# A change to a kernel

A Trainium2 kernel in raw Bass. Each change is traced through the code before it is run; then its result is given, and at the end why.

## The inputs

The reference program's inputs, by name, type and shape:

~~~text
L0_attn_x: float32 [2, 512, 256]
L0_attn_Wq: float32 [256, 256]
L0_attn_bq: float32 [256]
L0_attn_Wk: float32 [256, 256]
L0_attn_bk: float32 [256]
L0_attn_Wv: float32 [256, 256]
L0_attn_bv: float32 [256]
L0_ffn_gate_w: float32 [64, 256]
L0_ffn_w_gate_up: float32 [64, 352, 256]
L0_ffn_w_down: float32 [64, 256, 176]
L0_ffn_ws_gate_up: float32 [704, 256]
L0_ffn_ws_down: float32 [256, 352]
~~~

## The kernel

This version passes the check below. Parts that the changes do not touch are left out, as marked.

~~~python
from contextlib import ExitStack
import concourse.bass as bass
from concourse import mybir
P = 128
T, H = 1024, 256
NC = T // P
E, TOPK, F = 64, 6, 176
FS = 352
HEADS, D = 8, 32
HG = P // D
NG = H // P
SEQ_CHUNKS = 4
ROW = H + E
EXTRA = 2
TILES = E + EXTRA
RING = 16
TILE_BITS = 7
# ... lines 18 to 30 stand in the diff
C32W = _at
C32_LATE = C32["hmask"][0]
LATE = 4
AHEAD = 8
FIRST_LOADS = 12
# ... lines 36 to 40 left out
for _n, _w in (("tri", P), ("ones", P), ("place", 240), ("tok", NC * E), ("tokc", NC)):
# ... lines 42 to 44 left out
def build(nc, x, wq, wkv, bq, bkv, gate, sgu, sdn, w1, w2, c32, c16, out):
    f32, f16, i32 = mybir.dt.float32, mybir.dt.float16, mybir.dt.int32
    ALU = mybir.AluOpType
# ... lines 48 to 54 stand in the diff
        def sem(name):
            return ctx.enter_context(nc.semaphore(name))
        k32 = sb("k32", [P, C32W])
        k16 = sb("k16", [P, C16W], f16)
        def c_32(n):
            return k32[:, C32[n][0]:C32[n][1]]
        def c_16(n):
            return k16[:, C16[n][0]:C16[n][1]]
        ident = c_32("ident")
        def slab(name, words):
            return sb(name, [P, words])
        def view(s, at, *dims, dt=f32):
            n = 1
            for d in dims:
                n *= d
            v = s[:, at:at + n * mybir.dt.size(dt) // 4]
            if dt != f32:
                v = v.bitcast(dt)
            names = "abcd"[:len(dims)]
            return v.rearrange(f"p ({' '.join(names)}) -> p {' '.join(names)}", **dict(zip(names, dims)))
        tab_slab = slab("tab_slab", NC * ROW)
        tab = view(tab_slab, 0, NC, ROW)
        x_again = view(tab_slab, 0, NC, H)
        x_slab = slab("x_slab", NC * H)
        x_sb = view(x_slab, 0, NC, H)
        qT = view(x_slab, 0, NG, T)
        xnT = sb("xnT", [P, NG, T])
        stats = sb("stats", [P, NC, 6])
        mv = sb("mv", [P, NC, 2])
        rs = sb("rs", [P, 4, NC])
        gate_sb = sb("gate_sb", [P, NG, E])
        wq_sb = sb("wq_sb", [P, NG, H])
        wkv_sb = sb("wkv_sb", [P, NG, 2 * H])
        bq_sb = sb("bq_sb", [P, NG])
        bkv_sb = sb("bkv_sb", [P, 2 * H])
        sdn_sb = sb("sdn_sb", [P, 3, H])
        LG = NC * (E + 2)
        NE = NC * E
        route = slab("route", 2 * LG + 2 * NE)
        lg = view(route, 0, NC, E + 2)
# ... lines 95 to 98 left out
        digits = slab("digits", AHEAD * ROW)
        qT_lo = view(digits, 0, NG, T)
        lo_i = view(digits, 0, NE, dt=i32)
        hi_i = view(digits, NE, NE, dt=i32)
# ... lines 103 to 108 stand in the diff
        rank_f = sb("rank_f", [P, NE])
        top8 = sb("top8", [P, NC, 8])
        neg_max = sb("neg_max", [P, NC])
        sm = sb("sm", [P, 4, NC])
        chosen = sb("chosen", [P, NC, E], f16)
# ... lines 114 to 122 stand in the diff
        ov_i = sb("ov_i", [P, E], i32)
        ov_n = sb("ov_n", [1, 1], i32)
        ov_e = sb("ov_e", [1, EXTRA], i32)
# ... lines 126 to 131 left out
        ov_idx = sb("ov_idx", [P, 2], i32)
        ov_t = sb("ov_t", [P, 2])
        ov_comb = sb("ov_comb", [P, E])
        with nc.sbuf_tensor("w1_ring", [P, RING * W1C], f32) as ring:
            w1_sb = view(ring, 0, RING, W1C)
        with nc.sbuf_tensor("first_slots", [P, FIRST_LOADS * W1C], f32), \
                nc.sbuf_tensor("xn_hi", [P, NG, T], f32) as xn_hi, nc.sbuf_tensor("xn_lo0", [P, T], f32) as xn_lo0:
# ... lines 139 to 142 left out
        qbd_hi, qbd_lo = sb("qbd_hi", [P, 2, HG, P]), sb("qbd_lo", [P, 2, HG, P])
# ... lines 144 to 146 left out
        with nc.sbuf_tensor("first_w2_slots", [P, FIRST_LOADS * H], f32), \
                nc.sbuf_tensor("wkv_lo", [P, NG, 2 * H], f32) as wkv_lo:
            pass
        w2_slab = slab("w2_slab", RING * H)
        w2_sb = view(w2_slab, 0, RING, H)[0:F2]
        ks = view(w2_slab, 0, NC, H)
# ... lines 153 to 159 stand in the diff
        wkv_hi = xT_both.rearrange("p (k a) h -> p k (a h)", k=NG)
        sdn_lo = xT_both[:, 0:3, :]
        sg = sb("sg", [P, 2, F])
        act = sb("act", [P, 2, 2 * P])
# ... lines 164 to 177 stand in the diff
        sgu_sb = sb("sgu_sb", [P, NG, 2 * FS])
        res = sb("res", [P, 2, H])
        ps = [ctx.enter_context(nc.psum_tensor(f"ps{b}", [P, 512], f32)) for b in range(8)]
        x_in = [sem(f"x_in{n}") for n in range(4)]
# ... lines 182 to 189 left out
        w_in = [sem(f"w_in{s}") for s in range(RING)]
        dve_step = sem("dve_step")
        pool_step = sem("pool_step")
# ... lines 193 to 203 left out
        zero_ready = sem("zero_ready")
        xhi_ready, wkv_hi_ready, xlo_ready, wkv_lo_ready = (
            sem("xhi_ready"), sem("wkv_hi_ready"), sem("xlo_ready"), sem("wkv_lo_ready"))
# ... lines 207 to 241 stand in the diff
            return ap.unsqueeze(2).to_broadcast(shape)
# ... lines 243 to 245 left out
        def fetched_at(k):
# ... lines 247 to 252 stand in the diff
            for n in range(4):
                sp.dma_start(x_sb[:, 2 * n:2 * n + 2, :], x_v[:, 2 * n:2 * n + 2, :]).then_inc(x_in[n], 16)
            sp.dma_start(k32[:, 0:P], c32[:, 0:P]).then_inc(ident_in, 16)
            sp.dma_start(gate_sb[:], gate).then_inc(gate_in, 16)
            sp.dma_start(wq_sb[:], wq).then_inc(wq_in, 16)
# ... lines 258 to 260 left out
            sp.dma_start(wkv_sb[:], wkv).then_inc(wkv_in, 16)
            sp.dma_start(k32[:, P:C32_LATE], c32[:, P:C32_LATE]).then_inc(c32_in, 16)
            def load_expert(slot, e):
                sp.dma_start(w1_sb[:, slot, :], w1[e, :, :]).then_inc(w_in[slot], 16)
                sp.dma_start(w2_sb[:, slot, :], w2[e, :, :]).then_inc(w_in[slot], 16)
            for s in range(RING):
                if s == FIRST_LOADS:
                    sp.wait_ge(rows_in[1], 16)
                    sp.wait_ge(kv_ps, NC)
# ... lines 270 to 302 stand in the diff
                with sp.Fori(0, n_ov) as j:
                    sp.wait_ge(y_ps, j + TILES)
                    sp.sem_inc(sp_waited, 1)
                    sp.wait_ge(ov_expert_ready, j + (EXTRA + 1))
                    sp.sem_inc(sp_waited, 1)
                    e = sp.value_load(ov_e[0:1, 0:1], min_val=0, max_val=E - 1)
                    sp.dma_start(w1_sb[:, 0, :], w1[bass.ds(e, 1), :, :].rearrange("a p c -> p (a c)"))\
# ... lines 310 to 319 stand in the diff
            for k in range(2):
                sp.wait_ge(out_done[k], 16 * (NC // 2))
        @block.gpsimd
        def _(pool):
            nc.gpsimd.memset(zero[:], 0.0).then_inc(zero_ready, 1)
            nc.gpsimd.memset(silu_try[:], 0.0).then_inc(silu_zero, 1)
# ... lines 326 to 335 stand in the diff
                G.tensor_tensor(rr(xn_lo[k][:]), xnT[:, k, :], xn_hi[:, k, :], ALU.subtract).then_inc(xlo_ready, 1)
            pool.wait_ge(wkv_hi_ready, 1)
            G.tensor_tensor(rr(wkv_lo[:]), wkv_sb[:], wkv_hi, ALU.subtract).then_inc(wkv_lo_ready, 1)
            pool.wait_ge(chosen_ready, 1)
            pool.wait_ge(ex_ready, NC)
            G.tensor_tensor(exm[:], ex[:], chosen[:], ALU.mult).then_inc(exm_ready, 1)
# ... lines 342 to 348 left out
            G.tensor_tensor(tab[:, :, H:ROW], exm[:], bc(sm[:, 3, :], [P, NC, E]), ALU.mult).then_inc(comb_ready, 1)
# ... lines 350 to 352 left out
            nc.gpsimd.memset(rows[:], 0.0).then_inc(zero_ready, 1)
            pool.wait_ge(zero_ready, 2)
            pool.wait_ge(table_out, 32)
            def gather(r):
                pool.indirect_dma_start(
# ... lines 358 to 367 stand in the diff
            def fetch(t, k):
# ... lines 369 to 389 stand in the diff
                with pool.Fori(0, n_ov) as j:
                    pool.wait_ge(ov_idx_ready, j + 1)
                    pool.sem_inc(pool_waited, 1)
                    pool.indirect_dma_start(
                        out=rows[:, 0, :], out_offset=None, in_=table,
# ... lines 395 to 405 stand in the diff
            for g in range(NG):
                ins = G.tensor_tensor(qT_lo[:, g, :], qT[:, g, :], q_round[:, g, :], ALU.subtract)
                ins.then_inc(q_low, 1)
            pool.wait_ge(sdn_hi_ready, 2)
            G.tensor_tensor(rr(sdn_lo[:, 0:2, :]), sdn_sb[:, 0:2, :], sdn_hi[:, 0:2, :], ALU.subtract)\
                .then_inc(sdn_lo_ready, 1)
            last = FS - 2 * P
            G.tensor_tensor(rr(sdn_lo[0:last, 2, :]), sdn_sb[0:last, 2, :], sdn_hi[0:last, 2, :], ALU.subtract)\
# ... lines 414 to 449 stand in the diff
            nc.scalar.activation(rs[:, 1, :], rs[:, 0, :], ACT.Sqrt).then_inc(std_ready, 1)
            for n in range(2):
                act_e.wait_ge(xnT_ps, n + 1)
                nc.scalar.copy(xnT[:, 0, n * 512:(n + 1) * 512], ps[n][:]).then_inc(xnT_a, 1)
            for k, ready in enumerate((xnT_a, xnT_v)):
                act_e.wait_ge(ready, 2)
                nc.scalar.copy(rr(xn_hi[:, k, :]), xnT[:, k, :]).then_inc(xhi_ready, 1)
            act_e.wait_ge(wkv_in, 16)
            nc.scalar.copy(rr(wkv_hi), wkv_sb[:]).then_inc(wkv_hi_ready, 1)
# ... lines 459 to 474 left out
            def split_w(i, k):
                t = i * RING + k
                act_e.wait_ge(w_in[k % RING], i * 32 + 32 * (k // RING + 1))
                if not (isinstance(t, int) and t < 4):
                    act_e.wait_ge(gu_ps, t - 3)
                nc.scalar.copy(rr(w_hi[:, k % 4, :]), w1_sb[:, k % RING, 0:4 * F]).then_inc(whi_sb, 1)
            def evac_xT(t, k):
# ... lines 482 to 484 left out
                nc.scalar.copy(rr(xT[:, k % 2, :]), ps[k % 2][:, 0:H]).then_inc(xT_sb, 1)
# ... lines 486 to 490 left out
            def evac_aT(t, k):
                act_e.wait_ge(aT_ps, t + 1)
                if not (isinstance(t, int) and t < 2):
                    act_e.wait_ge(y_ps, t - 1)
                nc.scalar.copy(aT[:, k % 2, :], ps[4 + k % 2][:, 0:2 * P]).then_inc(aT_sb, 1)
# ... lines 496 to 503 stand in the diff
                if c == NC - 3:
# ... lines 505 to 532 left out
            n_ov = act_e.value_load(ov_n[0:1, 0:1], min_val=0, max_val=E - 1)
            with act_e.If(n_ov > 0):
                with act_e.Fori(0, n_ov) as j:
                    act_e.wait_ge(ov_w_in, j * 32 + 32)
                    nc.scalar.copy(rr(w_hi[:, 0, :]), w1_sb[:, 0, 0:4 * F]).then_inc(whi_sb, 1)
                    act_e.wait_ge(xT_ps, j + (TILES + 1))
                    nc.scalar.copy(rr(xT[:, 0, :]), ps[0][:, 0:H]).then_inc(xT_sb, 1)
                    act_e.wait_ge(gu_ps, j + (TILES + 1))
                    nc.scalar.activation(sg[:, 0, :], ps[2][:, 0:F], ACT.Silu).then_inc(sg_sb, 1)
# ... lines 542 to 548 stand in the diff
            act_e.wait_ge(shared_in, 64)
            last = FS - 2 * P
            nc.scalar.copy(rr(sdn_hi[:, 0:2, :]), sdn_sb[:, 0:2, :]).then_inc(sdn_hi_ready, 1)
            nc.scalar.copy(rr(sdn_hi[0:last, 2, :]), sdn_sb[0:last, 2, :]).then_inc(sdn_hi_ready, 1)
# ... lines 553 to 557 left out
            def q_high_heads(u):
                c, g = u // 2, u % 2
                if u >= 2:
                    act_e.wait_ge(s_ps, u - 1)
# ... lines 562 to 564 left out
                ins.then_inc(qhi_sb, 1)
# ... lines 566 to 588 left out
        def _(dve):
            step = [0]
            def link(ins):
                step[0] += 1
                ins.then_inc(dve_step, 1)
                dve.wait_ge(dve_step, step[0])
# ... lines 595 to 625 left out
            V.memset(top8[:, :, TOPK:8], BIG).then_inc(shifted_ready, 1)
# ... lines 627 to 630 left out
            V.tensor_tensor(chosen[:], lg[:, :, 0:E], lgm[:, :, 0:E], ALU.not_equal).then_inc(chosen_ready, 1)
# ... lines 632 to 649 left out
            V.tensor_tensor(sm[:, 3, :], sm[:, 3, :], sm[:, 2, :], ALU.mult).then_inc(share_ready, 1)
            for a in range(16 - LO_POOL):
                ins = V.tensor_scalar(lo_hot[:, :, a, :], lo_h.rearrange("p (n e) -> p n e", e=8), float(a), None,
                                      ALU.is_equal)
            ins.then_inc(hot_ready, 1)
            dve.wait_ge(c32_in, 16)
            dve.wait_ge(diag_ps, 1)
# ... lines 657 to 668 stand in the diff
            link(V.tensor_scalar(ov_i[:], ps[6][:, 0:E], -1.0, 0.0, ALU.add, ALU.max))
            link(V.tensor_scalar(ov_i[:], ov_i[:], TILE_BITS, None, ALU.arith_shift_right))
            link(V.tensor_copy(ov[:, 0, :], ov_i[:]))
            link(V.tensor_tensor_scan(ov[:, 1, :], ov_ones[:], ov[:, 0, :], 0.0, ALU.mult, ALU.add))
            V.tensor_scalar(ov_n[:], ov[0:1, 1, E - 1:E], float(-EXTRA), 0.0, ALU.add, ALU.max).then_inc(ov_ready, 1)
            V.tensor_tensor(ov[:, 2, :], ov[:, 1, :], ov[:, 0, :], ALU.subtract).then_inc(counts_read, 1)
            dve.wait_ge(counts_read, 1)
            def gate_up(t, k, comb):
# ... lines 677 to 679 left out
                V.scalar_tensor_tensor(act[:, k % 2, 0:F], ps[2 + k % 2][:, F:2 * F], comb, sg[:, k % 2, :],
                                       ALU.mult, ALU.mult).then_inc(act_sb, 1)
            def w_low(t, k):
# ... lines 683 to 685 left out
                V.tensor_tensor(rr(w_lo[:, k % 2, :]), w1_sb[:, k % RING, 0:4 * F], w_hi[:, k % 4, :],
                                ALU.subtract).then_inc(wlo_sb, 1)
# ... lines 688 to 691 left out
            def extra_expert(n, chained):
# ... lines 693 to 695 left out
                chained(V.tensor_tensor(ov[:, 3, :], ov_one[:, n, :], c_32("iota_e"), ALU.mult))
                chained(V.tensor_reduce(ov_s[:, 0:1], ov[:, 3, :], AX, ALU.add))
                V.tensor_copy(ov_e[:, n:n + 1], ov_s[0:1, 0:1]).then_inc(ov_expert_ready, 1)
# ... lines 699 to 705 left out
            def extra_select(n, chained):
                chained(V.tensor_tensor(ov_sel[:], rank_f[:].rearrange("p (c e) -> p c e", e=E),
                                        ov_one[:, n, :].unsqueeze(1).to_broadcast([P, NC, E]), ALU.mult))
            def extra_place(n, chained):
# ... lines 710 to 713 left out
                return V.tensor_tensor(ov_hot[:, part, :], c_32("iota_s").unsqueeze(1).to_broadcast(shape),
                                       bc(ov_adj[:, part], shape), ALU.is_equal)
            def extra_hot(n, chained):
                hot_half(0)
            def extra_hot_rest(n, chained):
                hot_half(1).then_inc(ov_hot_ready, 1)
            def extra_weight(r, n, chained):
                chained(V.tensor_tensor(ov_comb[:], rows[:, r, H:ROW], ov_one[:, n, :], ALU.mult))
                chained(V.tensor_reduce(ov_s[:, 4:5], ov_comb[:], AX, ALU.add))
# ... lines 723 to 729 stand in the diff
            dve.wait_ge(act_zero, 1)
# ... lines 731 to 733 left out
            def expert_dve(t, k, first=False, last=False):
# ... lines 735 to 737 left out
                if last and k >= RING - 1:
                    if k < RING + EXTRA - 1:
                        j = k - (RING - 1)
                        dve.wait_ge(sg_sb, E + j + 1)
                        extra_weight((k + 1) % AHEAD, j, link)
                        gate_up(E + j, k + 1, ov_s[:, 4:5])
                else:
# ... lines 745 to 760 stand in the diff
                piece(n, link)
# ... lines 762 to 764 left out
            for k in range(4, RING + EXTRA):
                if k - 1 in LISTED:
                    dve.wait_ge(y_sb, E - RING + k - 1)
# ... lines 768 to 772 left out
            n_ov = dve.value_load(ov_n[0:1, 0:1], min_val=0, max_val=E - 1)
            def ov_body(j):
# ... lines 775 to 781 left out
                dve.wait_ge(ov_list_ps, j + (EXTRA + 1))
# ... lines 783 to 789 stand in the diff
                dve.wait_ge(ov_rows_in, j * 16 + 16)
                extra_weight(0, 0, olink)
                w_low(j + TILES, 0)
                x_low(j + TILES, 0)
                dve.wait_ge(sg_sb, j + (TILES + 1))
                V.scalar_tensor_tensor(act[:, 0, 0:F], ps[2][:, F:2 * F], ov_s[:, 4:5], sg[:, 0, :],
                                       ALU.mult, ALU.mult).then_inc(act_sb, 1)
                assert count[0] == OV_LINKS, count
            OV_LINKS = 14
            with dve.If(n_ov > 0):
# ... lines 800 to 805 stand in the diff
            dve.wait_ge(q_sb, 4)
            dve.wait_ge(y_ps, n_ov + TILES)
# ... lines 808 to 810 left out
            for n in range(6):
# ... lines 812 to 819 stand in the diff
                                ALU.mult).then_inc(prod_sb, 1)
                if n < 2:
                    for f in extra[4 + 2 * n:6 + 2 * n]:
                        f()
                    if n == 1:
                        dve.wait_ge(kvb_ready, NC)
                        for c in range(NC):
                            V.tensor_tensor(ks[:, c, :], kv[:, c, 0:H], c_32("kscale"), ALU.mult).then_inc(ks_ready, 1)
                elif n in (3, 4):
                    dve.wait_ge(q_low, NG)
                    half = n - 3
                    for g in range(NG):
                        dve.wait_ge(kT_a, NG * half + g + 1)
                        part = slice(half * 512, (half + 1) * 512)
# ... lines 834 to 844 stand in the diff
                dve.wait_ge(s_ps, u + 1)
                if u >= 2:
# ... lines 847 to 860 stand in the diff
                    dve.wait_ge(st_ps, n_state)
                    if m == 0:
                        V.tensor_tensor(state[:, 0, g, :], ps[6 + n_state % 2][:, 0:P], c_32("bdmask"), ALU.mult)\
                            .then_inc(st_sb, 1)
                    else:
                        dve.wait_ge(st_sb, n_state - 1)
# ... lines 867 to 877 stand in the diff
            pe.wait_ge(zero_ready, 1)
            for _ in range(WARM_UP):
                mm(ps[7][:, 0:H], zero[:, 0:P], zero[:], start=True, stop=True)
# ... lines 881 to 1018 left out
            n_ov = pe.value_load(ov_n[0:1, 0:1], min_val=0, max_val=E - 1)
            with pe.If(n_ov > 0):
                with pe.Fori(0, n_ov) as j:
                    t = j + TILES
                    pe.wait_ge(y_sb, t)
                    pe.wait_ge(ov_hot_ready, j + (EXTRA + 1))
# ... lines 1025 to 1030 left out
            for m in range(6):
                n, f = m // 3, m % 3
                fw = P if f < 2 else FS - 2 * P
                if m in (3, 4):
                    if m == 3:
                        pe.wait_ge(kvb_ready, NC)
                        pe.wait_ge(y_sb, n_ov + TILES)
# ... lines 1038 to 1045 left out
                else:
                    pe.wait_ge(y_sb, TILES)
# ... lines 1048 to 1052 left out
            def scores(u):
                c, g = u // 2, u % 2
                if u >= 2:
                    pe.wait_ge(p_sb, u - 1)
# ... lines 1057 to 1063 stand in the diff
                             rr(b[:, u % 2, :, :].rearrange("p h i -> p (h i)")), start=(n == 0), stop=(n == 2))
                ins.then_inc(s_ps, 1)
# ... lines 1066 to 1071 left out
            for u in range(2 * NC):
# ... lines 1073 to 1082 left out
                if g == 0:
# ... lines 1084 to 1087 left out
                    if c >= 2:
                        pe.wait_ge(res_sb, c - 1)
# ... lines 1090 to 1103 left out
                ins.then_inc(o_ps, 1)
def _constants():
# ... lines 1106 to 1108 left out
    g = (np.float32(1.0) - np.exp2(betas).astype(np.float32)).astype(np.float64)
    a = {}
    a["ident"] = np.eye(P)
# ... lines 1112 to 1117 stand in the diff
    a["gc"] = g[head] ** P
    a["bdmask"] = (p[:, None] // D == p[None, :] // D)
    a["kscale"] = g[np.arange(H)[None, :] // D] ** (P - 1 - p)[:, None]
# ... lines 1121 to 1164 left out
~~~

## The check

Each version is built for the chip and then run in the instruction-level simulator with its race detector on. The run must end, and the outputs must be finite and agree with the reference within bounds. A version can fail by a data race, a semaphore race, a deadlock, NaN or inf, wrong values, a read of memory that it has not written, or a refusal by the build. The simulator fills memory that was never written with NaN and refuses most reads of bytes that still belong to an earlier tile. The race detector takes semaphore waits and drains, with what follows from them, as order. Queue order serves between TensorE's matmuls and transposes, except in the row-tile case below; on another engine it does not order a compute instruction's write after an earlier compute instruction's read, whatever the distance. It also counts as data races, when nothing orders them, two engines on one PSUM bank and 32-partition quadrant, reads included; two matmuls from different row tiles of one tiling mode into one bank and quadrant; and two Pool instructions in which different Q7 cores both read or both write the same 16 partitions, the cores being counted from each operand's start partition. A wait on an engine's compute instruction covers its earlier compute instructions. Most reads of SBUF or PSUM bytes last written under another tensor's name are refused, padding included.

## Change 1, to the kernel above

~~~diff
--- before.py
+++ after.py
@@ -18,13 +18,15 @@
 F1 = P
 F2 = F - F1
 W1C = 2 * 2 * F + H
-ACC_ROWS = T + P
+RESID_ROWS = T + P
+Y_BUFS = 4
 BIG = 3.0e38
 UNCHOSEN = 4096.0
 SKIP = 4096
+SUM_CHUNKS = 4
 C32 = {}
 _at = 0
-for _n, _w in (("ident", P), ("mask8", 8), ("padrow", 1), ("iota_e", E), ("iota_s", P), ("hmask", HG),
+for _n, _w in (("ident", P), ("mask8", 8), ("padrow", 1), ("iota_e", E), ("slot_e", E), ("slot_x", E), ("iota_s", P), ("hmask", HG),
                ("gc", NG), ("bdmask", P), ("kscale", H), ("qscale", NG * P), ("decay", HEADS * P)):
     C32[_n] = (_at, _at + _w)
     _at += _w
@@ -48,7 +50,8 @@
     ACT = mybir.ActivationFunctionType
     AX = mybir.AxisListType.X
     table = nc.dram_tensor("table", [T, ROW], f32, kind="Internal").ap()
-    acc = [nc.dram_tensor(f"acc{k}", [ACC_ROWS, H], f32, kind="Internal").ap() for k in range(2)]
+    routed = nc.dram_tensor("routed", [(TILES + 1) * P, H], f32, kind="Internal").ap()
+    resid = nc.dram_tensor("resid", [RESID_ROWS, H], f32, kind="Internal").ap()
     with ExitStack() as ctx:
         def sb(name, shape, dt=f32):
             return ctx.enter_context(nc.sbuf_tensor(name, shape, dt))
@@ -103,6 +106,7 @@
         lo_h = view(digits, 2 * NE, NE, dt=f16)
         hi_h = view(digits, 2 * NE + NE // 2, NE, dt=f16)
         ov_sel = view(route, NE, NC, E)
+        key = view(route, 0, NC, E)
         ov_hot = view(route, 2 * NE, NC, P, dt=f16)
         state = view(route, 0, 2, NG, P)
         st_t = view(route, 3 * NE, P)
@@ -114,9 +118,11 @@
         zero = sb("zero", [P, H])
         silu_try = sb("silu_try", [P, 1])
         diag = sb("diag", [P, 8, 8, 8], f16)
-        slot_t = sb("slot_t", [P, 2, E])
+        slot_t = sb("slot_t", [P, E])
         gidx = sb("gidx", [P, TILES], i32)
-        sidx = sb("sidx", [P, TILES], i32)
+        key_move = sb("key_move", [P, E])
+        key_top = sb("key_top", [P, NC, 8])
+        key_idx = sb("key_idx", [P, NC * 8], i32)
         ov = sb("ov", [P, 4, E])
         ov_one = sb("ov_one", [P, EXTRA, E])
         ov_ones = sb("ov_ones", [P, E])
@@ -153,7 +159,6 @@
         stmp = view(w2_slab, NC * H, 2, 512)
         pT = view(w2_slab, NC * H + 1024, 2, HG * P)
         gcol = sb("gcol", [P, AHEAD], i32)
-        scol = sb("scol", [P, 8], i32)
         rows = view(digits, 0, AHEAD, ROW)
         xT_both = sb("xT_both", [P, 4, H])
         xT, xT_lo = xT_both[:, 0:2, :], xT_both[:, 2:4, :]
@@ -164,14 +169,15 @@
         aT = sb("aT", [P, 2, 2 * P])
         with nc.sbuf_tensor("xn_lo1", [P, T], f32) as xn_lo1:
             xn_lo = (xn_lo0, xn_lo1)
-        y = sb("y", [P, 4, H])
+        y = sb("y", [P, Y_BUFS, H])
         sprod = y.rearrange("p (a b) h -> p a (b h)", a=2)
         kv = sb("kv", [P, NC, 2 * H])
         with nc.sbuf_tensor("one_hots", [P, 24 * NE // 2], f32) as hots:
             lo_hot = view(hots, 0, NC * 8, 16, 8, dt=f16)
             hi_hot = view(hots, 16 * NE // 2, 8, NC, E, dt=f16)
-        with nc.sbuf_tensor("routed_sums", [P, 2 * NC * H], f32) as sums:
-            acc_sb = [view(sums, 0, NC, H), view(sums, NC * H, NC, H)]
+        with nc.sbuf_tensor("token_rows", [P, SUM_CHUNKS * TOPK * H], f32) as parts:
+            part_sb = view(parts, 0, SUM_CHUNKS * TOPK, H)
+        total = aT
         w_split = slab("w_split", 6 * 4 * F)
         w_hi = view(w_split, 0, 4, 4 * F)
         w_lo = view(w_split, 4 * 4 * F, 2, 4 * F)
@@ -207,35 +213,38 @@
         q_ps, q_sb = sem("q_ps"), sem("q_sb")
         kv_ps, kv_sb = sem("kv_ps"), sem("kv_sb")
         rows_in = [sem(f"rows_in{r}") for r in range(AHEAD)]
-        gcol_ready, scol_ready = sem("gcol_ready"), sem("scol_ready")
+        gcol_ready = sem("gcol_ready")
         xT_ps, xT_sb, xlo_sb = sem("xT_ps"), sem("xT_sb"), sem("xlo_sb")
         whi_sb, wlo_sb = sem("whi_sb"), sem("wlo_sb")
         gu_ps, sg_sb, act_sb = sem("gu_ps"), sem("sg_sb"), sem("act_sb")
         aT_ps, aT_sb = sem("aT_ps"), sem("aT_sb")
         y_ps, y_sb = sem("y_ps"), sem("y_sb")
-        acc_done = [sem("acc_done0"), sem("acc_done1")]
+        y_out = [sem(f"y_out{b}") for b in range(Y_BUFS)]
+        resid_done, zero_row_out, keys_ready = sem("resid_done"), sem("zero_row_out"), sem("keys_ready")
+        parts_in = [sem(f"parts_in{n}") for n in range(SUM_CHUNKS)]
+        parts_read = sem("parts_read")
         act_zero, silu_zero = sem("act_zero"), sem("silu_zero")
         ov_hot_ready, ov_list_ps, ov_idx_ready, ov_expert_ready = (
             sem("ov_hot_ready"), sem("ov_list_ps"), sem("ov_idx_ready"), sem("ov_expert_ready"))
         ov_rows_in, ov_w_in = sem("ov_rows_in"), sem("ov_w_in")
         late_in = sem("late_in")
-        acc_in, x_again_in = sem("acc_in"), sem("x_again_in")
+        x_again_in = sem("x_again_in")
         sgu_ps, stmp_sb = sem("sgu_ps"), sem("stmp_sb")
         kvb_ready, qs_ready, ks_ready = sem("kvb_ready"), sem("qs_ready"), sem("ks_ready")
         prod_sb, shi_sb, slo_sb = sem("prod_sb"), sem("shi_sb"), sem("slo_sb")
         q_rounded, q_low, sdn_hi_ready, sdn_lo_ready = (
             sem("q_rounded"), sem("q_low"), sem("sdn_hi_ready"), sem("sdn_lo_ready"))
-        qhi_sb, qlo_sb = sem("qhi_sb"), sem("qlo_sb")
+        qhi_sb, qlo_dve, qlo_pool = sem("qhi_sb"), sem("qlo_dve"), sem("qlo_pool")
         kT_ps, kT_a, kT_v = sem("kT_ps"), sem("kT_a"), sem("kT_v")
         s_ps, p_sb = sem("s_ps"), sem("p_sb")
         o_ps, st_ps, st_sb = sem("o_ps"), sem("st_ps"), sem("st_sb")
-        xab_ready, res_sb = sem("xab_ready"), sem("res_sb")
+        res_sb = sem("res_sb")
         out_done = [sem("out_done0"), sem("out_done1")]
         sp_waited, pool_waited = sem("sp_waited"), sem("pool_waited")
         x_v = x.rearrange("(c p) h -> p c h", p=P)
         out_v = out.rearrange("(c p) h -> p c h", p=P)
+        resid_v = resid[0:T, :].rearrange("(c p) h -> p c h", p=P)
         table_v = table.rearrange("(c p) h -> p c h", p=P)
-        acc_v = [a.rearrange("(c p) h -> p c h", p=P) for a in acc]
         def rr(ap):
             return ap.bitcast(mybir.dt.float32r)
         def bc(ap, shape):
@@ -247,6 +256,8 @@
             if k < RING - AHEAD:
                 return k
             return k - LATE if RING - AHEAD <= k - LATE < RING + EXTRA - AHEAD else None
+        def y_stores(b):
+            return 16 * len(range(b, TILES, Y_BUFS))
         block = ctx.enter_context(nc.Block())
         @block.sync
         def _(sp):
@@ -270,33 +281,40 @@
                 if s >= PACE:
                     sp.wait_ge(w_in[s - PACE], 32)
                 load_expert(s, s)
+            sp.dma_start(resid[0:T, :].rearrange("(c p) h -> p c h", p=P), x_v).then_inc(resid_done, 16)
+            sp.dma_start(resid[T:RESID_ROWS, :], x[0:P, :]).then_inc(resid_done, 16)
+            sp.dma_start(routed[TILES * P:(TILES + 1) * P, :], zero[:]).then_inc(zero_row_out, 16)
+            def store_tile(t, k, row):
+                sp.wait_ge(y_sb, t + 1)
+                sp.sem_inc(sp_waited, 1)
+                sp.dma_start(row, y[:, k % Y_BUFS, :]).then_inc(y_out[k % Y_BUFS], 16)
             with sp.Fori(0, E // RING - 1) as i:
                 for s in range(RING):
-                    sp.wait_ge(y_ps, i * RING + (s + 1))
-                    sp.sem_inc(sp_waited, 1)
+                    store_tile(i * RING + s, s, routed[bass.ds((i * RING + s) * P, P), :])
                     sp.wait_ge(w_in[(s - LOOP_PACE) % RING], i * 32 + (64 if s >= LOOP_PACE else 32))
                     e = i * RING + (RING + s)
                     sp.dma_start(w1_sb[:, s, :], w1[bass.ds(e, 1), :, :].rearrange("a p c -> p (a c)"))\
                         .then_inc(w_in[s], 16)
                     sp.dma_start(w2_sb[:, s, :], w2[bass.ds(e, 1), :, :].rearrange("a p c -> p (a c)"))\
                         .then_inc(w_in[s], 16)
-            for j in range(EXTRA):
-                sp.wait_ge(y_ps, E - RING + j + 1)
-                sp.wait_ge(ov_expert_ready, j + 1)
-                e = sp.value_load(ov_e[0:1, j:j + 1], min_val=0, max_val=E - 1)
-                sp.dma_start(w1_sb[:, j, :], w1[bass.ds(e, 1), :, :].rearrange("a p c -> p (a c)"))\
-                    .then_inc(w_in[j], 16)
-                sp.dma_start(w2_sb[:, j, :], w2[bass.ds(e, 1), :, :].rearrange("a p c -> p (a c)"))\
-                    .then_inc(w_in[j], 16)
             late = [(sdn_sb[:, 0:2, :], sdn[0:2 * P, :].rearrange("(c p) h -> p c h", p=P), shared_in),
                     (sdn_sb[0:FS - 2 * P, 2, :], sdn[2 * P:FS, :], shared_in)]
             late += [(sgu_sb[:, n, :], sgu[:, n, :], shared_in) for n in range(NG)]
             half = (C32_LATE + C32W) // 2
             late += [(k32[:, lo:hi], c32[:, lo:hi], late_in) for lo, hi in ((C32_LATE, half), (half, C32W))]
-            late += [(x_again[:, 4 * n:4 * n + 4, :], x_v[:, 4 * n:4 * n + 4, :], x_again_in) for n in range(2)]
-            for n, (dst, src, done) in enumerate(late):
-                sp.wait_ge(y_ps, E - RING + EXTRA + n + 1)
-                sp.dma_start(dst, src).then_inc(done, 16)
+            for n in range(RING + EXTRA):
+                t = E - RING + n
+                store_tile(t, t, routed[t * P:(t + 1) * P, :])
+                if n < EXTRA:
+                    sp.wait_ge(ov_expert_ready, n + 1)
+                    e = sp.value_load(ov_e[0:1, n:n + 1], min_val=0, max_val=E - 1)
+                    sp.dma_start(w1_sb[:, n, :], w1[bass.ds(e, 1), :, :].rearrange("a p c -> p (a c)"))\
+                        .then_inc(w_in[n], 16)
+                    sp.dma_start(w2_sb[:, n, :], w2[bass.ds(e, 1), :, :].rearrange("a p c -> p (a c)"))\
+                        .then_inc(w_in[n], 16)
+                elif n - EXTRA < len(late):
+                    dst, src, done = late[n - EXTRA]
+                    sp.dma_start(dst, src).then_inc(done, 16)
             sp.wait_ge(ov_ready, 1)
             n_ov = sp.value_load(ov_n[0:1, 0:1], min_val=0, max_val=E - 1)
             with sp.If(n_ov > 0):
@@ -310,10 +328,10 @@
                         .then_inc(ov_w_in, 16)
                     sp.dma_start(w2_sb[:, 0, :], w2[bass.ds(e, 1), :, :].rearrange("a p c -> p (a c)"))\
                         .then_inc(ov_w_in, 16)
-            sp.wait_ge(acc_done[0], n_ov * 16 + 16 * (TILES // 2 + 1))
-            sp.wait_ge(acc_done[1], 16 * (TILES // 2 + 1))
-            for k in range(2):
-                sp.dma_start(acc_sb[k], acc_v[k][:, 0:NC, :]).then_inc(acc_in, 16)
+            sp.wait_ge(resid_done, n_ov * 16 + 32)
+            sp.sem_inc(sp_waited, 1)
+            for n in range(2):
+                sp.dma_start(x_again[:, 4 * n:4 * n + 4, :], resid_v[:, 4 * n:4 * n + 4, :]).then_inc(x_again_in, 16)
             for c in range(NC):
                 sp.wait_ge(res_sb, c + 1)
                 sp.dma_start(out_v[:, c, :], res[:, c % 2, :]).then_inc(out_done[c % 2], 16)
@@ -326,10 +344,6 @@
             nc.gpsimd.memset(act[:], 0.0).then_inc(act_zero, 1)
             pool.wait_ge(xn_ready, NC)
             pool.dma_start(table_v[:, :, 0:H], tab[:, :, 0:H]).then_inc(table_out, 16)
-            pool.wait_ge(zero_ready, 1)
-            for k in range(2):
-                pool.dma_start(acc_v[k], zero[:].unsqueeze(1).to_broadcast([P, ACC_ROWS // P, H]))\
-                    .then_inc(acc_done[k], 16)
             G = nc.gpsimd
             for k in range(NG):
                 pool.wait_ge(xhi_ready, k + 1)
@@ -358,10 +372,14 @@
                     out=rows[:, r, :], out_offset=None, in_=table,
                     in_offset=bass.IndirectOffsetOnAxis(ap=gcol[:, r:r + 1], axis=0),
                     bounds_check=T - 1, oob_is_err=False).then_inc(rows_in[r], 16)
-            def scatter(k):
-                pool.indirect_dma_start(
-                    out=acc[k % 2], out_offset=bass.IndirectOffsetOnAxis(ap=scol[:, k % 8:k % 8 + 1], axis=0),
-                    in_=y[:, k % 4, :], in_offset=None, compute_op=ALU.add).then_inc(acc_done[k % 2], 16)
+            def gather_parts(c):
+                if c >= SUM_CHUNKS:
+                    pool.wait_ge(parts_read, c - SUM_CHUNKS + 1)
+                for k in range(TOPK):
+                    pool.indirect_dma_start(
+                        out=part_sb[:, (c % SUM_CHUNKS) * TOPK + k, :], out_offset=None, in_=routed,
+                        in_offset=bass.IndirectOffsetOnAxis(ap=key_idx[:, c * 8 + k:c * 8 + k + 1], axis=0),
+                        bounds_check=TILES * P, oob_is_err=False).then_inc(parts_in[c % SUM_CHUNKS], 16)
             pool.wait_ge(gcol_ready, 1)
             for r in range(AHEAD):
                 gather(r)
@@ -369,21 +387,13 @@
                 pool.wait_ge(gcol_ready, t + 2)
                 pool.sem_inc(pool_waited, 1)
                 gather(k % AHEAD)
-            def store(t, k):
-                pool.wait_ge(y_sb, t + 1)
-                pool.wait_ge(scol_ready, t + 1)
-                pool.wait_ge(acc_done[k % 2], (t - k) * 8 + 16 * (k // 2 + 1))
-                pool.sem_inc(pool_waited, 1)
-                scatter(k)
             fetch(0, 0)
             with pool.Fori(0, E // RING - 1) as i:
                 for k in range(1, RING + 1):
                     fetch(i * RING + k, k)
-                    store(i * RING + (k - 1), k - 1)
             for k in range(1, RING + EXTRA + 1):
                 if fetched_at(k) is not None:
                     fetch(E - RING + fetched_at(k), fetched_at(k))
-                store(E - RING + k - 1, k - 1)
             pool.wait_ge(ov_ready, 1)
             n_ov = pool.value_load(ov_n[0:1, 0:1], min_val=0, max_val=E - 1)
             with pool.If(n_ov > 0):
@@ -395,11 +405,11 @@
                         in_offset=bass.IndirectOffsetOnAxis(ap=ov_idx[:, 0:1], axis=0),
                         bounds_check=T - 1, oob_is_err=False).then_inc(ov_rows_in, 16)
                     pool.wait_ge(y_sb, j + (TILES + 1))
-                    pool.wait_ge(acc_done[0], j * 16 + 16 * (TILES // 2 + 1))
+                    pool.wait_ge(resid_done, j * 16 + 32)
                     pool.sem_inc(pool_waited, 1)
                     pool.indirect_dma_start(
-                        out=acc[0], out_offset=bass.IndirectOffsetOnAxis(ap=ov_idx[:, 1:2], axis=0),
-                        in_=y[:, 0, :], in_offset=None, compute_op=ALU.add).then_inc(acc_done[0], 16)
+                        out=resid, out_offset=bass.IndirectOffsetOnAxis(ap=ov_idx[:, 1:2], axis=0),
+                        in_=y[:, 0, :], in_offset=None, compute_op=ALU.add).then_inc(resid_done, 16)
             pool.wait_ge(y_ps, n_ov + TILES)
             pool.sem_inc(pool_waited, 1)
             pool.wait_ge(q_rounded, 1)
@@ -414,36 +424,37 @@
                 .then_inc(sdn_lo_ready, 1)
             pool.wait_ge(late_in, 32)
             pool.wait_ge(q_low, NG)
-            def q_low_heads(u):
-                c, g = u // 2, u % 2
+            def q_low_heads(c):
+                g, u = 1, 2 * c + 1
                 if u >= 2:
                     pool.wait_ge(s_ps, u - 1)
                 G.tensor_tensor(rr(qbd_lo[:, u % 2, :, :]),
                                 qT_lo[:, g, c * P:(c + 1) * P].unsqueeze(1).to_broadcast([P, HG, P]),
-                                bc(c_32("hmask"), [P, HG, P]), ALU.mult).then_inc(qlo_sb, 1)
+                                bc(c_32("hmask"), [P, HG, P]), ALU.mult).then_inc(qlo_pool, 1)
             def low_product(n):
                 rows_n = P if n % 3 < 2 else last
                 cols = slice((n // 3) * 512, (n // 3 + 1) * 512)
                 pool.wait_ge(shi_sb, n + 1)
                 G.tensor_tensor(rr(sact_lo[0:rows_n, n % 3, cols]), sprod[0:rows_n, n % 2, :],
                                 sact_hi[0:rows_n, n % 3, cols], ALU.subtract).then_inc(slo_sb, 1)
-            for n in range(5):
-                low_product(n)
-                if n in (1, 2):
-                    q_low_heads(n - 1)
-            for c in range(NC):
-                if c < NC - 1:
-                    q_low_heads(2 * c + 2)
-                    q_low_heads(2 * c + 3)
-                if c == 0:
-                    low_product(5)
-                    pool.wait_ge(acc_in, 32)
-                    pool.wait_ge(x_again_in, 32)
-                G.tensor_tensor(acc_sb[1][:, c, :], acc_sb[1][:, c, :], acc_sb[0][:, c, :], ALU.add)\
-                    .then_inc(pool_step, 1)
-                pool.wait_ge(pool_step, c + 1)
-                G.tensor_tensor(acc_sb[1][:, c, :], acc_sb[1][:, c, :], x_again[:, c, :], ALU.add)\
-                    .then_inc(xab_ready, 1)
+            low_product(0)
+            pool.wait_ge(keys_ready, 1)
+            pool.wait_ge(zero_row_out, 16)
+            for b in range(Y_BUFS):
+                pool.wait_ge(y_out[b], y_stores(b))
+            low_product(1)
+            q_low_heads(0)
+            gather_parts(0)
+            low_product(2)
+            gather_parts(1)
+            low_product(3)
+            low_product(4)
+            gather_parts(2)
+            low_product(5)
+            for c in range(1, NC):
+                q_low_heads(c)
+                if c + 2 < NC:
+                    gather_parts(c + 2)
         @block.scalar
         def _(act_e):
             act_e.wait_ge(var_ready, 1)
@@ -496,8 +507,8 @@
             def evac_y(t, k, first):
                 act_e.wait_ge(y_ps, t + 1)
                 if not first:
-                    act_e.wait_ge(acc_done[k % 2], (t - k) * 8 + 16 * (k // 2))
-                nc.scalar.copy(y[:, k % 4, :], ps[6 + k % 2][:, 0:H]).then_inc(y_sb, 1)
+                    act_e.wait_ge(y_out[k % Y_BUFS], (t - k) * (16 // Y_BUFS) + 16 * (k // Y_BUFS))
+                nc.scalar.copy(y[:, k % Y_BUFS, :], ps[6 + k % 2][:, 0:H]).then_inc(y_sb, 1)
             for c in range(NC):
                 act_e.wait_ge(kv_ps, c + 1)
                 nc.scalar.copy(kv[:, c, :], ps[c % 4][:]).then_inc(kv_sb, 1)
@@ -542,7 +553,8 @@
                     act_e.wait_ge(aT_ps, j + (TILES + 1))
                     nc.scalar.copy(aT[:, 0, :], ps[4][:, 0:2 * P]).then_inc(aT_sb, 1)
                     act_e.wait_ge(y_ps, j + (TILES + 1))
-                    act_e.wait_ge(acc_done[0], j * 16 + 16 * (TILES // 2 + 1))
+                    act_e.wait_ge(y_out[0], y_stores(0))
+                    act_e.wait_ge(resid_done, j * 16 + 32)
                     nc.scalar.copy(y[:, 0, :], ps[6][:, 0:H]).then_inc(y_sb, 1)
             act_e.wait_ge(y_ps, n_ov + TILES)
             nc.scalar.copy(rr(q_round[:]), qT[:]).then_inc(q_rounded, 1)
@@ -657,12 +669,10 @@
             V.tensor_tensor(diag[:].rearrange("p g b e -> p (g b) e"), ps[7][:].rearrange("p (gb e) -> p gb e", e=8),
                             c_32("mask8").unsqueeze(1).to_broadcast([P, 64, 8]), ALU.mult).then_inc(diag_ready, 1)
             dve.wait_ge(slot_ps, 1)
-            def indices(lst, tmp, g_out, s_out):
-                V.tensor_scalar(tmp[0], lst, 0.0, float(SKIP + 1), ALU.is_equal, ALU.mult)
-                link(V.tensor_scalar(tmp[1], lst, 0.0, c_32("padrow"), ALU.is_equal, ALU.mult))
-                V.scalar_tensor_tensor(g_out, lst, -1.0, tmp[0], ALU.add, ALU.add)
-                return V.scalar_tensor_tensor(s_out, lst, -1.0, tmp[1], ALU.add, ALU.add)
-            link(indices(ps[4][:, 0:E], (slot_t[:, 0, :], slot_t[:, 1, :]), gidx[:, 0:E], sidx[:, 0:E]))
+            def indices(lst, tmp, g_out):
+                link(V.tensor_scalar(tmp, lst, 0.0, float(SKIP + 1), ALU.is_equal, ALU.mult))
+                return V.scalar_tensor_tensor(g_out, lst, -1.0, tmp, ALU.add, ALU.add)
+            link(indices(ps[4][:, 0:E], slot_t[:], gidx[:, 0:E]))
             V.tensor_copy(gcol[:], gidx[:, 0:AHEAD]).then_inc(gcol_ready, 1)
             V.tensor_copy(rank_f[:], rank_i[:])
             dve.wait_ge(rank_ps, 2)
@@ -723,7 +733,25 @@
             def extra_indices(n, bank):
                 dve.wait_ge(ov_list_ps, n + 1)
                 lst = bank[:, H:H + 1]
-                link(indices(lst, (ov_t[:, 0:1], ov_t[:, 1:2]), gidx[:, E + n:E + n + 1], sidx[:, E + n:E + n + 1]))
+                link(indices(lst, ov_t[:, 0:1], gidx[:, E + n:E + n + 1]))
+            def key_tiles(n, chained):
+                chained(V.scalar_tensor_tensor(key_move[:], ov[:, 2, :], float(P), c_32("slot_x"), ALU.mult,
+                                               ALU.subtract))
+                chained(V.scalar_tensor_tensor(key[:], rank_f[:].rearrange("p (c e) -> p c e", e=E), P - UNCHOSEN,
+                                               key_move[:].unsqueeze(1).to_broadcast([P, NC, E]), ALU.is_ge, ALU.mult))
+            def key_experts(n, chained):
+                chained(V.tensor_tensor(key[:], key[:], c_32("slot_e").unsqueeze(1).to_broadcast([P, NC, E]), ALU.add))
+            def key_ranks(n, chained):
+                chained(V.tensor_tensor(key[:], key[:], rank_f[:].rearrange("p (c e) -> p c e", e=E), ALU.add))
+            def key_chosen(n, chained):
+                chained(V.tensor_tensor(key[:], key[:], chosen[:], ALU.mult))
+            def key_rows(n, chained):
+                for c in range(NC):
+                    ins = V.max(key_top[:, c, :], key[:, c, :])
+                chained(ins)
+                V.tensor_scalar(key_idx[:], key_top[:].rearrange("p c k -> p (c k)"), -1.0, float(TILES * P),
+                                ALU.add, ALU.min)\
+                    .then_inc(keys_ready, 1)
             pieces = (extra_expert, extra_base, extra_select, extra_place, extra_hot, extra_hot_rest)
             w_low(0, 0)
             x_low(0, 0)
@@ -745,16 +773,15 @@
                     gate_up(t + 1, k + 1, rows[:, (k + 1) % AHEAD, bass.ds(t + (H + 1), 1)])
                 if ahead:
                     x_low(t + 2, k)
-                if not first:
-                    dve.wait_ge(acc_done[k % 2], (t - k) * 8 + 16 * (k // 2 - 1))
-                V.tensor_copy(scol[:, k % 8:k % 8 + 1], sidx[:, bass.ds(t, 1)]).then_inc(scol_ready, 1)
                 nxt = fetched_at(k) if last else k
                 if nxt is not None:
                     r = nxt % AHEAD
                     V.tensor_copy(gcol[:, r:r + 1], gidx[:, bass.ds(t - k + nxt + AHEAD, 1)]).then_inc(gcol_ready, 1)
             pieces_at = {0: (extra_expert, 0), 1: (extra_base, 0), 2: (extra_expert, 1), 3: (extra_base, 1),
                          4: (extra_select, 0), 5: (extra_place, 0), 6: (extra_hot, 0), 7: (extra_hot_rest, 0),
-                         8: (extra_select, 1), 9: (extra_place, 1), 10: (extra_hot, 1), 11: (extra_hot_rest, 1)}
+                         8: (extra_select, 1), 9: (extra_place, 1), 10: (extra_hot, 1), 11: (extra_hot_rest, 1),
+                         12: (key_tiles, 0), 13: (key_experts, 0), 14: (key_ranks, 0), 15: (key_chosen, 0),
+                         16: (key_rows, 0)}
             for k in range(4):
                 expert_dve(k, k, first=True)
                 piece, n = pieces_at[k]
@@ -783,7 +810,7 @@
                 lst = ps[7][:, H:H + 1]
                 V.tensor_scalar(ov_t[:, 0:1], lst, 0.0, float(SKIP + 1), ALU.is_equal, ALU.mult)
                 olink(V.tensor_scalar(ov_t[:, 1:2], lst, 0.0, c_32("padrow"), ALU.is_equal, ALU.mult))
-                dve.wait_ge(acc_done[0], j * 16 + 16 * (TILES // 2 + 1))
+                dve.wait_ge(resid_done, j * 16 + 32)
                 V.scalar_tensor_tensor(ov_idx[:, 0:1], lst, -1.0, ov_t[:, 0:1], ALU.add, ALU.add)
                 V.scalar_tensor_tensor(ov_idx[:, 1:2], lst, -1.0, ov_t[:, 1:2], ALU.add, ALU.add)\
                     .then_inc(ov_idx_ready, 1)
@@ -800,6 +827,13 @@
                 with dve.Fori(0, n_ov) as j:
                     ov_body(j)
             dve.wait_ge(late_in, 32)
+            def q_low_heads(c):
+                if c > 0:
+                    dve.wait_ge(s_ps, 2 * c - 1)
+                else:
+                    dve.wait_ge(q_low, NG)
+                V.tensor_tensor(rr(qbd_lo[:, 0, :, :]), qT_lo[:, 0, c * P:(c + 1) * P].unsqueeze(1).to_broadcast([P, HG, P]),
+                                bc(c_32("hmask"), [P, HG, P]), ALU.mult).then_inc(qlo_dve, 1)
             def bias_kv(c):
                 V.tensor_tensor(kv[:, c, :], kv[:, c, :], bkv_sb[:], ALU.add).then_inc(kvb_ready, 1)
             dve.wait_ge(kv_sb, NC)
@@ -812,8 +846,9 @@
                 rows_n = P if n % 3 < 2 else FS - 2 * P
                 dve.wait_ge(stmp_sb, n + 1)
                 if n == 0:
-                    dve.wait_ge(acc_done[0], n_ov * 16 + 16 * (TILES // 2 + 1))
-                    dve.wait_ge(acc_done[1], 16 * (TILES // 2 + 1))
+                    dve.wait_ge(resid_done, n_ov * 16 + 32)
+                    for b in range(Y_BUFS):
+                        dve.wait_ge(y_out[b], y_stores(b))
                 if n >= 2:
                     dve.wait_ge(slo_sb, n - 1)
                 V.tensor_tensor(sprod[0:rows_n, n % 2, :], ps[(n % 2) * 2 + 1][0:rows_n, :], stmp[0:rows_n, n % 2, :],
@@ -834,11 +869,29 @@
                         V.tensor_tensor(rr(kT_lo[:, g, part]), ps[4 + 2 * g + half][:], kT_hi[:, g, part],
                                         ALU.subtract).then_inc(kT_v, 1)
                 elif n == 2:
+                    q_low_heads(0)
                     for g in range(NG):
                         V.tensor_tensor(qsT[:, g, :].rearrange("p (c i) -> p c i", i=P),
                                         qT[:, g, :].rearrange("p (c i) -> p c i", i=P),
                                         c_32("qscale")[:, g * P:(g + 1) * P].unsqueeze(1).to_broadcast([P, NC, P]),
                                         ALU.mult).then_inc(qs_ready, 1)
+            def sum_parts(c):
+                slot = c % SUM_CHUNKS
+                dve.wait_ge(parts_in[slot], 16 * TOPK * (c // SUM_CHUNKS + 1))
+                link(V.tensor_reduce(total[:, c % 2, :],
+                                     part_sb[:, slot * TOPK:(slot + 1) * TOPK, :].rearrange("p k h -> p h k"),
+                                     AX, ALU.add))
+                if c == 0:
+                    dve.wait_ge(x_again_in, 32)
+                V.tensor_tensor(total[:, c % 2, :], total[:, c % 2, :], x_again[:, c, :], ALU.add)\
+                    .then_inc(parts_read, 1)
+            def finish(c):
+                dve.wait_ge(parts_read, c + 1)
+                dve.wait_ge(o_ps, 2 * (c + 1))
+                if c >= 2:
+                    dve.wait_ge(out_done[c % 2], 16 * (c // 2))
+                V.tensor_tensor(res[:, c % 2, :], ps[4 + c % 2][:, 0:H], total[:, c % 2, :],
+                                ALU.add).then_inc(res_sb, 1)
             n_state = 0
             for u in range(2 * NC):
                 c, g = u // 2, u % 2
@@ -847,14 +900,10 @@
                     dve.wait_ge(o_ps, u - 1)
                 V.tensor_tensor(pT[:, u % 2, :], ps[u % 2][:],
                                 c_32("decay")[:, g * HG * P:(g + 1) * HG * P], ALU.mult).then_inc(p_sb, 1)
+                if g == 0 and c + 1 < NC:
+                    q_low_heads(c + 1)
                 if u >= 2 and u % 2 == 0:
-                    finish = c - 1
-                    dve.wait_ge(xab_ready, finish + 1)
-                    dve.wait_ge(o_ps, 2 * (finish + 1))
-                    if finish >= 2:
-                        dve.wait_ge(out_done[finish % 2], 16 * (finish // 2))
-                    V.tensor_tensor(res[:, finish % 2, :], ps[4 + finish % 2][:, 0:H], acc_sb[1][:, finish, :],
-                                    ALU.add).then_inc(res_sb, 1)
+                    finish(c - 1)
                 if c % SEQ_CHUNKS < SEQ_CHUNKS - 1:
                     m = c % SEQ_CHUNKS
                     n_state += 1
@@ -867,11 +916,9 @@
                         link(V.tensor_tensor(st_t[:], ps[6 + n_state % 2][:, 0:P], c_32("bdmask"), ALU.mult))
                         V.scalar_tensor_tensor(state[:, m % 2, g, :], state[:, (m - 1) % 2, g, :],
                                                c_32("gc")[:, g:g + 1], st_t[:], ALU.mult, ALU.add).then_inc(st_sb, 1)
-            dve.wait_ge(xab_ready, NC)
-            dve.wait_ge(o_ps, 2 * NC)
-            dve.wait_ge(out_done[(NC - 1) % 2], 16 * ((NC - 1) // 2))
-            V.tensor_tensor(res[:, (NC - 1) % 2, :], ps[4 + (NC - 1) % 2][:, 0:H], acc_sb[1][:, NC - 1, :],
-                            ALU.add).then_inc(res_sb, 1)
+                if g == 1:
+                    sum_parts(c)
+            finish(NC - 1)
         @block.tensor
         def _(pe):
             mm = nc.tensor.matmul
@@ -1057,7 +1104,7 @@
                 else:
                     pe.wait_ge(prod_sb, 5)
                 pe.wait_ge(qhi_sb, u + 1)
-                pe.wait_ge(qlo_sb, u + 1)
+                pe.wait_ge(qlo_dve if g == 0 else qlo_pool, c + 1)
                 passes = ((kT_hi, qbd_hi), (kT_lo, qbd_hi), (kT_hi, qbd_lo))
                 for n, (a, b) in enumerate(passes):
                     ins = mm(ps[u % 2][:], rr(a[:, g, c * P:(c + 1) * P]),
@@ -1112,6 +1159,8 @@
     a["mask8"] = (p[:, None] % 8 == np.arange(8)[None, :])
     a["padrow"] = (T + 1 + p)[:, None]
     a["iota_e"] = np.tile(np.arange(E), (P, 1))
+    a["slot_e"] = np.tile(np.arange(E) * P + UNCHOSEN + 1, (P, 1))
+    a["slot_x"] = np.tile((np.arange(E) - (E - 1)) * P, (P, 1))
     a["iota_s"] = np.tile(np.arange(P), (P, 1))
     a["hmask"] = (p[:, None] // D == np.arange(HG)[None, :])
     head = np.arange(NG)[None, :] * HG + p[:, None] // D
~~~

### Trace

1. The diff, hunk by hunk.
 - Constants: `Y_BUFS = 4`, `SUM_CHUNKS = 4`, `RESID_ROWS`; k32 gains `slot_e` and `slot_x` before `iota_s`.
 - DRAM: `acc` becomes `routed` [8576, 256] and `resid` [1152, 256].
 - SBUF: `key` on route words 0..511; new `key_move`, `key_top`, `key_idx`; `sidx` and `scol` removed; `slot_t` halved.
 - `routed_sums` (2*8*256 = 4096 words) becomes `token_rows` (4*6*256 = 6144 words); `total = aT`.
 - Semaphores: `y_out`, `resid_done`, `zero_row_out`, `keys_ready`, `parts_in`, `parts_read`, `qlo_dve`, `qlo_pool` replace `acc_done`, `scol_ready`, `acc_in`, `xab_ready`, `qlo_sb`.
 - SP stores every y tile outside the overflow loop; Pool gathers six rows per token; ACT's `evac_y` waits on `y_out`.
 - DVE computes keys, g = 0 low heads, `sum_parts` and `finish`; PE waits on the split qlo semaphores.

2. y ring. `evac_y` waits `y_out[k % Y_BUFS]` for `(t - k) * 4 + 16 * (k // 4)`. For t = 4 that is 16, the store of tile 0. For t = 20 (k = 4, i = 1) it is 64 + 16 = 80, the stores of 0, 4, 8, 12, 16. For t = 64 (k = 16) it is 192 + 64 = 256, sixteen stores. A bank's next store needs `y_sb` t + 5, which follows that wait, so one DMA per semaphore is in flight. This closes.

3. Can the `zero` row store read before the memset? SP's printed waits include `sp.wait_ge(rows_in[1], 16)`; Pool issues that gather after `pool.wait_ge(zero_ready, 2)`. The order follows transitively.

4. `resid_done`: two DMAs give 32, and only 32 or more is awaited. Overflow scatter j waits j*16 + 32, adds 16, and SP reads `resid_v` after n_ov*16 + 32. No intermediate count is used. `padrow` - 1 = T + p stays below 1152.

5. Keys. With a chosen rank stored as r - 4096 (as `P - UNCHOSEN` implies), key = 128e + r + 1, and -1 gives row 128e + r. For r >= 128 the move adds 128*ov2 - 128*(e - 63), giving (63 + ov2)*128 + r, the first extra tile at r = 128. Past tile 65 the `min` gives 8448, the zero row, inside `bounds_check=TILES * P` and inside 8576 rows. The lines that form rank_i are left out. The last `V.max` is chained before `key_top` is read, and `keys_ready` follows it. The slot constants lie before `hmask`, hence in the `c32_in` load that DVE awaits.

6. Low heads. DVE writes `qbd_lo[:, 0]` and Pool `qbd_lo[:, 1]`; reuse waits are `s_ps` 2c - 1 on DVE (scores u = 2c - 2 done) and u - 1 = 2c on Pool (u = 2c - 1 done). PE waits c + 1 on the matching one. For c = 1 on DVE, `q_low_heads(1)` runs at u = 0 after `s_ps` 1. No cycle appears: Pool's g = 1 head at c needs only scores that earlier heads allow.

7. Parts semaphores. Six DMAs give 96 on `parts_in[slot]`; `sum_parts` waits 96, then 192 for c >= 4. `gather_parts(4)` waits `parts_read` 1, which the second add of `sum_parts(0)` raises after the linked reduce. Counting is sound.

8. Where does `token_rows` live? It is opened by `with nc.sbuf_tensor("token_rows", ...)` and the block ends before `w_split = slab("w_split", 6 * 4 * F)`. Like `one_hots` before it, its space is released and the following tensors are placed on it; language semantics say the tile is deallocated on leaving the context. `w_split` is 6*4*176 = 4224 words, so it takes words 0..4223 of that space. Next, with no allocation between, come `sgu_sb` [P, 2, 704] = 1408 words (4224..5631) and `res` [P, 2, 256] = 512 words (5632..6143). The old sums reached 4095, inside w_split. The new tensor reaches 6143, over all of `sgu_sb` and `res`.

9. Slots of 1536 words: slot 0 is 0..1535, slot 1 1536..3071, slot 2 3072..4607, slot 3 4608..6143. Slots 0 and 1 touch only `w_split`, which is finished: Pool waited `y_ps` n_ov + TILES, hence every matmul that read it. Slot 2 covers `sgu_sb` words 0..383; slot 3 covers the rest of `sgu_sb` from word 384 and rows 22 and 23, which are exactly `res[:, 0, :]` and `res[:, 1, :]`.

10. Is `sgu_sb` dead when `gather_parts(2)` is issued? It follows `low_product(4)`, whose `shi_sb` 5 follows `prod_sb` 5. Shared product m = 5 (n = 1, f = 2) reads gate columns 256..351 of `sgu_sb` if laid out gate first, inside words 0..383. `prod_sb` 5 says nothing about m = 5. Some of the lines there are left out, so whether this is a race is not settled.

11. Is `res` kept apart from slot 3? Pool at c = 1 runs `q_low_heads(1)` (u = 3, wait `s_ps` 2) and then `gather_parts(3)`, whose c = 3 < 4 takes no `parts_read` wait. Those DMAs write rows 22 and 23. DVE at u = 2 runs `finish(0)`, waiting `parts_read` 1, `o_ps` 2, and no `out_done`; it writes `res[:, 0, :]`. DVE meets `parts_in[3]` first in `sum_parts(3)` at u = 7. So the gather's write and `finish(0)`'s write have no order either way, and SP's output DMA reads the same bytes. The Trainium skill's DMA page says the full completion count is what tells that data has landed; no such wait stands between these two.

12. Further on, `finish(1)` and `finish(2)` write `res` at u = 4 and u = 6, before `sum_parts(3)` at u = 7 reads rows 22 and 23 of `token_rows`. That read would meet bytes last written as `res`, or sums of wrong rows. Chunk 7 reuses slot 3 and has the same trouble.

13. `total = aT`: its PE readers end with `y_ps` n_ov + TILES, which DVE awaits before the shared loop. `total[:, c % 2]` is rewritten in `sum_parts(c + 2)` at u = 2c + 5, after `finish(c)` at u = 2c + 2; the completion of that read would need an intervening wait, but step 11 does not depend on it.

14. Weighing: the unordered writes of `gather_parts(3)` and `finish(0)` on `res` hold on every schedule, with the `sgu_sb` overlap possibly met a little earlier and of the same kind. The refused or wrong read in `sum_parts(3)` comes later. The forecast is a data race in SBUF between the Pool-issued gathers and tensors laid on the same bytes.

Verdict before the run: it fails with a data race (chance of passing: 6 in 100).

### Result

The version failed with a data race.

~~~text
RaceCondition: Single-core race (core 0)
WRITE(res) without proper synchronization with prior op WRITE(token_rows) that updates parts_in3 to 80, but this WRITE only waited on parts_in3 >= 0. The prior op is SDMA packets on SWDGE queue 0 (qPoolDynamic) engines 0,1,2,3,4,5,6,7,8,9,10,11,12,13,14,15 (#90 on engine 0).
Prior Instruction I-1051 :  PL DMACopy out=[dt.float32@token_rows_set+5632:[[6144, 128], [1, 256]]] in=[dt.float32@routed_set:[[256, 8576], [1, 256]], dt.int32@key_idx_set+28:[[64, 128], [1, 1]], R[Pool_val_8448_1049]] queue=qPoolDynamic mode=Copy oob_is_err=False cce_op=AluOpType.bypass single_packet=False ant_dge_precooked=False  update:S[parts_in3]+=16
Current Instruction I-2864 : DVE TensorTensor wait:S[o_ps]>=2 out=[dt.float32@res_set:[[512, 128], [1, 256]]] in=[dt.float32@ps4_set:[[512, 128], [1, 256]], dt.float32@aT_set:[[512, 128], [1, 256]]] op=AluOpType.add  update:S[res_sb]++1
~~~

## Trying a fix

Step 11 found it. The gather to `token_rows_set+5632` with `key_idx_set+28` is chunk 3, k = 4, row 22, and brings `parts_in3` to 80; `res_set` with `o_ps` >= 2 is `finish(0)`. Step 8's 6144 words against `w_split`'s 4224 are the root.

~~~diff
--- before.py
+++ after.py
@@ -24,5 +24,5 @@
 UNCHOSEN = 4096.0
 SKIP = 4096
-SUM_CHUNKS = 4
+SUM_CHUNKS = 2
 C32 = {}
 _at = 0
@@ -450,10 +450,9 @@
             low_product(3)
             low_product(4)
-            gather_parts(2)
             low_product(5)
             for c in range(1, NC):
                 q_low_heads(c)
-                if c + 2 < NC:
-                    gather_parts(c + 2)
+                if c + 1 < NC:
+                    gather_parts(c + 1)
         @block.scalar
         def _(act_e):
~~~

Two slots take 3072 words, inside the dead 4224 of `w_split`, so `sgu_sb` and `res` are clear. Chunk c + 1 now waits `parts_read` c, raised by `sum_parts(c - 1)` at u = 2c - 1, whose scores need only Pool heads up to c - 1, issued earlier; no cycle follows. Counts reach 96 times 4. The remaining risk is a hidden fault in the key arithmetic, in `total`, or in left-out lines. Chance of passing: 80 in 100.

The patched version passed the check.

The run confirms that two slots inside `w_split` clear the race and that the moved gathers neither deadlock nor miscount; the patched version was not run on a chip. The patch cures the fault by separating the bytes, `sgu_sb` included. It gives up lookahead: chunk 2's gather leaves the low products and waits for `parts_read` 1, and later chunks are gathered one chunk ahead instead of two. That no cycle follows rested partly on PE lines left out.

## Why change 1 failed

The deciding rule is the detector's: a write over the destination of an earlier DMA needs a semaphore wait or a drain that covers that DMA, or an order that follows from one. The Trainium skill's DMA page says the same of landed data: the full completion count shows it. Before the change, `routed_sums` took 4096 words and stayed inside `w_split`.

A chip would be harmed: one buffer's words overwrite the other's, corrupting an output chunk or chunk 3's sum (not run).

The trace in hindsight. The forecast was right by the reported cause. Steps 8, 9 and 11 decided it, and they hold: the layout in words, the rows that fall on `res`, and the missing wait in `finish(0)`. The message settles the layout inference. The `sgu_sb` overlap of step 10 rested on left-out lines, and the message does not name it. The patched version has neither that overlap nor the overwritten sums of step 12. Step 13's doubt closes in the code: the `link` in `sum_parts(c + 1)` lies between `finish(c)` and `sum_parts(c + 2)`.

To carry over. When a tensor scoped by a closed `with` block grows, lay out in words the tensors allocated after it, and check for every one it newly covers that its accesses and the grown buffer's are ordered, and that neither overwrites data the other still needs.
